# A change to a kernel

A Trainium2 kernel in raw Bass. Each change is traced through the code before it is run; then its result is given, and at the end why.

## The inputs

The reference program's inputs, by name, type and shape:

~~~text
x: float32 [2, 512, 256]
ctx_1024: float32 [2, 1024, 256]
mask_BxS2_if0: int32 [2, 1024]
g_xattn: float32 [4]
g_ffn: float32 [4]
L0_xattn_Wk: float32 [256, 256]
L0_xattn_bk: float32 [256]
L0_xattn_Wv: float32 [256, 256]
L0_xattn_bv: float32 [256]
L0_xattn_Wq: float32 [256, 256]
L0_xattn_bq: float32 [256]
L0_xattn_Woff: float32 [80, 256]
L0_xattn_boff: float32 [80]
L0_xattn_Wo: float32 [256, 256]
L0_xattn_bo: float32 [256]
L0_ffn_rhs: float32 [256, 256]
L1_xattn_Wq: float32 [16, 256, 8]
L1_xattn_Wk: float32 [16, 256, 8]
L1_xattn_Wv: float32 [16, 256, 8]
L1_xattn_Wo: float32 [128, 256]
L1_ffn_Wg: float32 [256, 8]
L1_ffn_bg: float32 [8]
L1_ffn_W1: float32 [8, 256, 1024]
L1_ffn_W2: float32 [8, 1024, 256]
L2_xattn_Wq: float32 [256, 256]
L2_xattn_bq: float32 [256]
L2_xattn_Wk: float32 [256, 256]
L2_xattn_bk: float32 [256]
L2_xattn_Wv: float32 [256, 256]
L2_xattn_bv: float32 [256]
L2_xattn_Wo: float32 [256, 256]
L2_xattn_bo: float32 [256]
L2_ffn_w1_w: float32 [1024, 256]
L2_ffn_w1_s: float32 [1024]
L2_ffn_w2_w: float32 [1024, 256]
L2_ffn_w2_s: float32 [1024]
L2_ffn_h1_w: float32 [1024, 1024]
L2_ffn_h1_s: float32 [1024]
L2_ffn_h2_w: float32 [1024, 1024]
L2_ffn_h2_s: float32 [1024]
L2_ffn_w3_w: float32 [256, 1024]
L2_ffn_w3_s: float32 [256]
L3_xattn_Wq: float32 [256, 32]
L3_xattn_bq: float32 [32]
L3_xattn_Wk: float32 [256, 32]
L3_xattn_bk: float32 [32]
L3_xattn_Wv: float32 [256, 32]
L3_xattn_bv: float32 [32]
L3_xattn_Wo: float32 [32, 256]
L3_xattn_bo: float32 [256]
L3_ffn_W_r: float32 [256, 256]
L3_ffn_W_k: float32 [256, 256]
L3_ffn_W_v: float32 [256, 256]
L3_ffn_mu_r: float32 [256]
L3_ffn_mu_k: float32 [256]
~~~

## The kernel

This version passes the check below. Parts that the changes do not touch are left out, as marked.

~~~python
from contextlib import ExitStack
import concourse.bass as bass
from concourse import mybir
F32 = mybir.dt.float32
BF16 = mybir.dt.bfloat16
F32R = mybir.dt.float32r
I32 = mybir.dt.int32
ALU = mybir.AluOpType
ACT = mybir.ActivationFunctionType
AX = mybir.AxisListType
P = 128
D = 256
DC = D // P
B = 2
S = 512
M = 1024
T = B * S
NT = T // P
QT = S // P
CT = B * M
NCT = CT // P
CH = 512
# ... lines 23 to 30 left out
ROWS = M + S + 8
ATT = {1: (16, 8, 256 ** -0.5), 2: (16, 16, 0.25), 3: (8, 4, 1.0 / float(32.0 ** 0.5))}
HG = 2
KT = M // P
PARTS = 2
PROD = 3
HALF_P = P // HG
# ... lines 38 to 40 left out
NGROUPS = {l: B * ATT[l][0] // HG for l in ATT}
GROUP0 = {l: sum(NGROUPS[i] for i in range(1, l)) for l in range(1, 5)}
EW = {l: ATT[l][0] * ATT[l][1] for l in ATT}
EC = {l: max(1, EW[l] // P) for l in ATT}
PREP0 = {l: sum(EC[i] * CT // CH for i in range(1, l)) for l in range(1, 5)}
QCH0 = {l: sum(EC[i] * T // CH for i in range(1, l)) for l in range(1, 5)}
GEN_STEPS = M // WIN - 1
# ... lines 48 to 54 left out
def chunk_of(k):
    l = next(l for l in ATT if k < PREP0[l + 1])
    j = k - PREP0[l]
    return l, min(P, EW[l]), j // (CT // CH), j % (CT // CH)
# ... lines 59 to 80 left out
PBUFS = 4
KCHUNKS = PREP0[4]
PREP_BANKS = (2, 3, 4, 5)
VW = sum(EW.values())
V0 = {l: sum(EW[i] for i in range(1, l)) for l in ATT}
# ... lines 86 to 92 left out
KV_FIRST = QT + 2
KV_SEQ = [b * KT + i for b in range(B) for i in (0, KT - 1, *range(1, QT + 1))] + [b * KT + i for b in range(B) for i in range(QT + 1, KT - 1)]
assert KCHUNKS == 2 * NT == NCT
# ... lines 96 to 193 left out
def build(nc, io):
    with ExitStack() as ctx:
# ... lines 196 to 203 left out
        kparts = {l: nc.dram_tensor(f"kparts{l}", [ATT[l][0] * ATT[l][1], PROD, CT], F32).ap() for l in ATT}
        qparts = {l: nc.dram_tensor(f"qparts{l}", [ATT[l][0] * ATT[l][1], PROD, T], F32).ap() for l in ATT}
# ... lines 206 to 210 left out
        with nc.sbuf_tensor("ctxT", [P, DC, CT], F32) as ctxT:
            pass
        g_x = [sb(f"g_x{i}", [P, DC, T], F32R) for i in range(2)]
        scan_buf = [ctxT[:, i // 2, i % 2 * GC:(i % 2 + 1) * GC] for i in range(GLU_RAW)]
        scan_bits = ctxT[:, 1, GC:2 * GC].bitcast(I32)
# ... lines 216 to 220 left out
        before = sb("before", [P, P], BF16)
# ... lines 222 to 230 left out
        with nc.sbuf_tensor("arena", [P, ARENA], F32) as arena:
# ... lines 232 to 258 left out
        for l in ATT:
            e = ATT[l][0] * ATT[l][1]
# ... lines 261 to 265 left out
        vaug = {l: sb(f"vaug{l}", [P, NCT, ATT[l][0], ATT[l][1] + 1]) for l in ATT}
# ... lines 267 to 269 left out
        ld_w0, ld_bkv, ld_q0, ld_prep, ld_small, ld_late = (sem(n) for n in (
            "ld_w0", "ld_bkv", "ld_q0", "ld_prep", "ld_small", "ld_late"))
        ld_x = [sem(f"ld_x{b}") for b in range(B)]
        ld_ctx = [sem(f"ld_ctx{b}") for b in range(B)]
        consts_ready, tanh_ready = sem("consts_ready"), sem("tanh_ready")
        kv0_mm, kv0_ready = sem("kv0_mm"), sem("kv0_ready")
        table_written = [sem(f"table_written{i}") for i in range(4)]
# ... lines 277 to 281 left out
        prod_ready, prod_used, u_ready = (sem(n) for n in ("prod_ready", "prod_used", "u_ready"))
# ... lines 283 to 322 left out
        a_wk = {l: r.take([DC, EW[l]]) for l in ATT}
        a_wv = r.take([DC, VW])
        a_bk = {l: r.take([EC[l]]) for l in (2, 3)}
# ... lines 326 to 333 left out
        a_maskc, a_mpart = r.take([B, M // P]), r.take([B])
# ... lines 335 to 414 left out
        def table_dmas(n):
            return sum(1 + (KV_SEQ[i] % KT == KT - 1) for i in range(n % 4, n + 1, 4))
# ... lines 417 to 430 left out
            def link(self, ins):
                self.n += 1
                ins.then_inc(self.s, 1)
                self.eng.wait_ge(self.s, self.n)
        def bc(ap, shape):
            return ap.to_broadcast(shape)
        def by_row(prod):
            return prod.rearrange("p j e -> p (j e)").rearrange("p (e j) -> p e j", j=WIN)
        def expert_part(eng, e, part):
            i, half = e % MOE_BUFS, part % 2
            if part < 2:
                eng.dma_start(mw1[i][:, half], io["w1"][e][half * P:(half + 1) * P, :]).then_inc(unit_w[i], 16)
            else:
                fs = slice(half * FM // 2, (half + 1) * FM // 2)
                eng.dma_start(mw2[i][:, fs], io["w2"][e].rearrange("(c p) n -> p c n", p=P)[:, fs]).then_inc(unit_w[i], 16)
        def expert_load(eng, e):
            for part in range(4):
                expert_part(eng, e, part)
        def glu_first_load(eng, i):
            if i < 4:
                eng.dma_start(gsc[:, i], io[("s1", "s2", "sh1", "sh2")[i]]).then_inc(glu_ld, 16)
            elif i == 4:
                eng.dma_start(gs3, io["s3"].partition_broadcast(P)).then_inc(glu_ld, 16)
            else:
                glu_chunk_load(eng, i - 5)
        def glu_chunk_load(eng, n):
            eng.dma_start(g_raw[n % GLU_RAW], io["glu_w"][GLU_ORDER[n]]).then_inc(glu_raw[n % GLU_RAW], 16)
        @block.sync
        def _(sp):
            def ld(dst, src, s):
                sp.dma_start(dst, src).then_inc(s, 16)
            def rows(a):
                return a.rearrange("(c p) n -> p c n", p=P)
            def spread(a, n=P):
                return a.partition_broadcast(n)
            x_in, ctx_in = io["x"].rearrange("(t p) d -> p t d", p=P), rows(io["ctxT"])
            ld(x[:, 0:QT], x_in[:, 0:QT], ld_x[0])
            ld(a_w0kv, rows(io["w0kv"]), ld_w0)
            ld(ctxT[:, :, 0:3 * P], ctx_in[:, :, 0:3 * P], ld_w0)
            ld(ctxT[:, :, M - P:M], ctx_in[:, :, M - P:M], ld_w0)
            ld(a_bkv, spread(io["b0kv"]), ld_bkv)
            ld(a_w0q, rows(io["w0q"]), ld_q0)
            ld(a_bq0T, io["b0qT"], ld_q0)
            ld(a_woff, rows(io["woff"]), ld_q0)
# ... lines 475 to 489 stand in the diff
                               ap=[[2 * D, P], [2 * D, WIN], [1, D]])
            def window_load(n, t, col):
                if n >= NWIN:
                    sp.wait_ge(prod_ready, n - NWIN + 1)
                sp.dma_start(a_win[n % NWIN], window(t, col, 0)).then_inc(win_ld[n % NWIN], 16)
            for t in range(NT):
                last = t // QT * KV_FIRST + t % QT + 2
                for n in range(max(0, last - 3), last + 1):
                    sp.wait_ge(table_written[n % 4], 16 * table_dmas(n))
# ... lines 499 to 504 stand in the diff
                with sp.If(uncovered):
                    if col == 0 and tiles[0] == 0:
                        for b in range(B):
                            sp.dma_start(kv_table[b, BACK + M:BACK + M + S, :], kv_table[b, BACK:BACK + S, :]).then_inc(table_written[0], 16)
                        sp.wait_ge(table_written[0], 16 * (table_dmas(NCT - 4) + B))
                    for t in tiles:
                        with sp.Fori(1, M // WIN) as s:
                            sp.wait_ge(gen_used, s + (col * NT + t) * GEN_STEPS)
                            sp.dma_start(gwin, window(t, col, s)).then_inc(gen_ld, 16)
            def late_loads(l):
                n = min(EW[l], P)
                ld(w[l]["q"][:], rows(io[f"wq{l}"]), ld_late)
                ld(w[l]["o"][:], io[f"wo{l}"].rearrange("(c p) n -> p c n", p=n), ld_late)
                if l > 1:
                    ld(w[l]["bq"][:], io[f"bq{l}"], ld_late)
                    ld(w[l]["bv"][:], io[f"bv{l}"], ld_late)
                    ld(w[l]["bo"][:], io[f"bo{l}"].rearrange("(o n) -> o n", o=1), ld_late)
            general_windows(0, range(QT))
            for t in range(2):
                window_load(NT + t, t, 1)
            for n in range(NCT - 4, NCT):
                sp.wait_ge(table_written[n % 4], 16 * table_dmas(n))
            ld(i8w, io["i8rhsT"].rearrange("(c p) n -> p c n", p=P), i8_w)
            ld(wo0[:], rows(io["w0o"]), ld_late)
            ld(bo0[:], io["b0o"].rearrange("(o n) -> o n", o=1), ld_late)
            for t in range(2, QT):
                window_load(NT + t, t, 1)
                late_loads(t - 1)
            general_windows(0, range(QT, NT))
            for t in range(QT, NT):
                window_load(NT + t, t, 1)
                if t == QT:
                    late_loads(3)
            general_windows(1, range(NT))
            def load_rows(l, g, dst, src, cols):
                H, dh, _ = ATT[l]
                gi, h0 = GROUP0[l] + g, (g % (H // HG)) * HG
                for i in range(HG):
                    head = src[(h0 + i) * dh:(h0 + i + 1) * dh, :, cols].rearrange("d c t -> (d c) t")
                    at = i * HALF_P + SHIFT_ROWS
                    sp.dma_start(dst[i][at:at + PROD * dh].bitcast(F32), head).then_inc(kq_ld[gi % KQ_BUFS], 16)
            def keys_load(l, g):
                gi, b = GROUP0[l] + g, g // (ATT[l][0] // HG)
                if g < KQ_BUFS:
                    sp.wait_ge(kq_clear, cleared(l, g) if g else cleared(l, 0) - 1)
                else:
                    sp.wait_ge(st_mm, KT * (gi - KQ_BUFS + 1))
                load_rows(l, g, [Kc[gi % KQ_BUFS]] * HG, kparts[l], slice(b * M, (b + 1) * M))
            def queries_load(l, g):
                gi, b = GROUP0[l] + g, g // (ATT[l][0] // HG)
# ... lines 555 to 558 left out
                k = QCH0[l] + g % (ATT[l][0] // HG) * HG * ATT[l][1] // P * 2 + b
# ... lines 560 to 588 left out
            def moe_loads():
                sp.wait_ge(x_ready, 3 * NT)
                ld(wg, rows(io["wg"]), moe_small)
                ld(bg, spread(io["bg"]), moe_small)
                sp.wait_ge(slots_zeroed, 32)
                sp.wait_ge(scattered, 16 * NT)
                for e in range(E_MOE):
                    ld(unit_in[0:SUB, e], unit_rows(slot_in, e), unit_x[min(e, 1)])
# ... lines 597 to 608 left out
                with sp.If(over):
                    for j in range(OVER):
# ... lines 611 to 613 left out
                        sp.dma_start(mw1[0], io["w1"][bass.ds(e, 1)].rearrange("o (c p) n -> p (o c) n", p=P)).then_inc(over_w, 16)
                        sp.dma_start(mw2[0], io["w2"][bass.ds(e, 1)].rearrange("o (c p) n -> p (o c) n", p=P)).then_inc(over_w, 16)
# ... lines 616 to 624 left out
            def mix_loads():
                sp.wait_ge(x_ready, 7 * NT)
                for dst, n in ((mwr, "w_r"), (mwk, "w_k"), (mwv, "w_v")):
                    ld(dst, rows(io[n]), fin_ld)
                ld(mmu[:, 0], io["mu_r"], fin_ld)
                ld(mmu[:, 1], io["mu_k"], fin_ld)
# ... lines 631 to 643 left out
            for t in range(NT):
                sp.wait_ge(x_ready, 8 * NT - NT + t + 1)
                sp.dma_start(io["out"][t * P:(t + 1) * P, :], x[:, t, :]).then_inc(stored, 16)
            sp.wait_ge(stored, 16 * NT)
        @block.gpsimd
        def _(pool):
# ... lines 650 to 658 left out
            for l in ATT:
                pool.memset(vaug[l][:].rearrange("p t h e -> p (t h) e")[:, :, ATT[l][1]], 1.0).then_inc(ones_rows, 1)
# ... lines 661 to 715 left out
            pool.wait_ge(prepv_mm, NCT)
            keys_ones(1, 0).then_inc(kq_clear, 1)
            inverse_deviation(1)
            for l in ATT:
# ... lines 720 to 741 left out
        def _(act):
# ... lines 743 to 745 left out
                    c, h = i % 2, i // 2
                    act.wait_ge(xnT_mm, LN_AT[stage] * 4 + i + 1)
                    act.activation(xnT[:, c, h * CH:(h + 1) * CH], bank[i], ACT.Copy).then_inc(xnT_ready, 1)
            def ctx_evac(l, width):
                n, ec = min(P, width), max(1, width // P)
                for i in range(2 * ec):
                    c, h = i % ec, i // ec
                    act.wait_ge(ctxT_mm, CTX_BANKS0[l] + i + 1)
                    act.activation(xnT[0:n, c, h * CH:(h + 1) * CH], bank[i][0:n, :], ACT.Copy).then_inc(ctxT_ready, 1)
            def kv0_store(n):
                b, i = KV_SEQ[n] // KT, KV_SEQ[n] % KT
                act.wait_ge(kv0_ready, n + 1)
                src = a_kv0[n % 4]
                act.dma_start(kv_table[b, BACK + i * P:BACK + (i + 1) * P, :], src).then_inc(table_written[n % 4], 16)
                if i == KT - 1:
                    act.dma_start(kv_table[b, 0:BACK, :], src[P - BACK:P]).then_inc(table_written[n % 4], 16)
            def kv0_copy(n):
                act.wait_ge(kv0_mm, n + 1)
                act.wait_ge(table_written[n % 4], 16 * table_dmas(n - 4))
                act.activation(a_kv0[n % 4], bank[4 + n % 2], ACT.Copy).then_inc(kv0_ready, 1)
            def tokens0_evac(b):
                for c in range(DC):
                    act.wait_ge(xnT_mm, DC * b + c + 1)
                    act.activation(xnT[:, c, b * CH:(b + 1) * CH], bank[LN0_BANKS[b][c]], ACT.Copy).then_inc(xnT_ready, 1)
            def queries0_evac(b):
                for c in range(DC):
                    act.wait_ge(qT0_mm, DC * b + c + 1)
                    act.activation(a_qT0[:, c, b * CH:(b + 1) * CH], bank[QT0_BANKS[b][c]], ACT.Identity, bias=a_bq0T[:, c:c + 1]).then_inc(qT0_ready, 1)
            def query_rows(b):
                for i in range(b * QT // 2, (b + 1) * QT // 2):
                    act.wait_ge(q0_mm, i + 1)
                    act.activation(a_q0[:, 2 * i:2 * i + 2, :].rearrange("p t d -> p (t d)"), bank[QT_BANKS[i]], ACT.Copy).then_inc(q0_ready, 1)
            def row_weights(t):
                for j in range(WIN):
                    ins = act.activation(a_W[:, t, :, j], a_u[:, t, :], ACT.Abs, scale=-1.0, bias=a_pos[:, t, j:j + 1])
                ch.link(ins)
                act.activation(a_W[:, t], a_W[:, t], ACT.Relu, scale=-1.0, bias=onesf[:, 0:1]).then_inc(w_ready, 1)
            tokens0_evac(0)
            for n in range(3):
                kv0_store(n)
            act.wait_ge(ld_q0, 16 * 3)
            queries0_evac(0)
            kv0_store(3)
            query_rows(0)
# ... lines 790 to 807 stand in the diff
            for n in (10, 12, 14):
                row_weights(n // 2 - 1)
                kv0_copy(n)
                kv0_store(n)
                kv0_copy(n + 1)
                kv0_store(n + 1)
            act.wait_ge(sub0_ready, 1)
            act.activation(a_sc[:, 0:QT], a_sc[:, 0:QT], ACT.Exp, scale=0.5 * HD0 ** -0.5).then_inc(exp0_ready, 1)
            row_weights(NT - 1)
            act.wait_ge(ld_small, 16 * 4)
            act.activation(tgx[:], gx[:], ACT.Tanh).then_inc(tanh_ready, 1)
            act.activation(tgf[:], gf[:], ACT.Tanh).then_inc(tanh_ready, 1)
            act.wait_ge(ld_prep, 16 * 6)
            act.wait_ge(ones_rows, 3)
            def store_parts(k):
                l, n, c, q = chunk_of(k)
                parts, rows = a_parts[k % PBUFS][0:n].bitcast(F32), kparts[l][c * P:c * P + n, :, q * CH:(q + 1) * CH]
                act.wait_ge(prepk_lo, k + 1)
                act.dma_start(rows[:, 0:PARTS], parts).then_inc(prep_st[k % PBUFS], 16)
                act.dma_start(rows[:, PARTS], parts[:, 0]).then_inc(prep_st[k % PBUFS], 16)
            def prepare(k):
                l, n, c, q = chunk_of(k)
                if k > STORE_LAG - 1:
                    store_parts(k - STORE_LAG)
                act.wait_ge(prepk_mm, k + 1)
                if k >= PBUFS:
                    act.wait_ge(prep_st[k % PBUFS], 16 * PARTS * (k // PBUFS))
                src, dst = bank[PREP_BANKS[k % 4]][0:n, :], a_parts[k % PBUFS][0:n, 0]
                if l == 1:
                    ins = act.activation(dst, src, ACT.Copy)
                else:
                    ins = act.activation(dst, src, ACT.Identity, bias=a_bk[l][0:n, c:c + 1])
                ins.then_inc(prepk_hi, 1)
                act.wait_ge(prepv_mm, k + 1)
                for l in ATT:
                    ins = act.activation(vaug[l][:, k, :, 0:ATT[l][1]], bank[QT_BANKS[k % 4]][:, V0[l]:V0[l] + EW[l]].rearrange("p (h d) -> p h d", h=ATT[l][0]), ACT.Copy)
                ins.then_inc(prepv_evac, 1)
            for k in range(KCHUNKS):
                prepare(k)
                if k == 5:
                    act.wait_ge(sub0_ready, 2)
                    act.activation(a_sc[:, QT:], a_sc[:, QT:], ACT.Exp, scale=0.5 * HD0 ** -0.5).then_inc(exp0_ready, 1)
            for k in range(KCHUNKS - STORE_LAG, KCHUNKS):
                store_parts(k)
# ... lines 852 to 864 left out
            def q_store(l, k, i):
                n, j = min(P, EW[l]), k - QCH0[l]
                c, q = j // 2, j % 2
                act.wait_ge(qp_lo if i else qp_hi, k + 1)
                rows, copies = qparts[l][c * P:c * P + n, :, q * CH:(q + 1) * CH], 1 if i else PARTS
                act.dma_start(rows[:, PARTS:] if i else rows[:, 0:PARTS],
                              bc(qph[k % 2][i][0:n].bitcast(F32).unsqueeze(1), [n, copies, CH])).then_inc(qp_st[k % 2], 16)
            def attention(l):
                H, dh, scale = ATT[l]
                n = min(P, EW[l])
# ... lines 875 to 924 left out
            act.wait_ge(prepv_mm, NCT + 1)
# ... lines 926 to 936 left out
            def scan_loads(first, last):
                for n in range(first, min(last, GLU_CHUNKS)):
                    if n >= GLU_RAW:
                        act.wait_ge(scan_done, n - GLU_RAW + 1)
                    act.dma_start(scan_buf[n % GLU_RAW], io["glu_w"][n]).then_inc(glu_raw[n % GLU_RAW], 16)
# ... lines 942 to 977 left out
        def _(pe):
# ... lines 979 to 1003 left out
            def kv0_products(first, last):
                for n in range(first, last):
                    t = KV_SEQ[n]
                    if t not in KV_EARLY:
                        pe.wait_ge(ld_ctx[t // KT], 16)
                    if n >= 2:
                        pe.wait_ge(kv0_ready, n - 1)
                    for c in range(DC):
                        ins = pe.matmul(bank[4 + n % 2], ctxT[:, c, t * P:(t + 1) * P], a_w0kv[:, c, :], start=(c == 0), stop=(c == DC - 1 and n < KV_FIRST))
                    if n >= KV_FIRST:
                        ins = pe.matmul(bank[4 + n % 2], onesf[0:1, :], a_bkv[0:1, :], start=False, stop=True)
                    ins.then_inc(kv0_mm, 1)
            def tokens0(b):
                for t in range(b * QT, (b + 1) * QT):
                    pe.wait_ge(xn_ready, t + 1)
                    for c in range(DC):
                        ins = pe.transpose(bank[LN0_BANKS[b][c]][:, t % QT * P:(t % QT + 1) * P], xn[:, t, c * P:(c + 1) * P], ident[:])
                        if t % QT == QT - 1:
                            ins.then_inc(xnT_mm, 1)
            def queries0(b):
                pe.wait_ge(xnT_ready, DC * (b + 1))
                for c in range(DC):
                    for i in range(DC):
                        ins = pe.matmul(bank[QT0_BANKS[b][c]], a_w0q[:, i, c * P:(c + 1) * P], xnT[:, i, b * CH:(b + 1) * CH], start=(i == 0), stop=(i == DC - 1))
                    ins.then_inc(qT0_mm, 1)
            def query_rows(b):
                pe.wait_ge(qT0_ready, DC * (b + 1))
                for t in range(b * QT, (b + 1) * QT):
                    for c in range(DC):
                        ins = pe.transpose(q0_bank(t)[:, c * P:(c + 1) * P], a_qT0[:, c, t * P:(t + 1) * P], ident[:])
                    if t % 2:
                        ins.then_inc(q0_mm, 1)
            def offsets(b):
                for t in range(b * QT, (b + 1) * QT):
                    o = bank[2 + b][:, (t % QT) * HK:(t % QT + 1) * HK]
                    for i in range(DC):
                        ins = pe.matmul(o, a_qT0[:, i, t * P:(t + 1) * P], a_woff[:, i, :], start=(i == 0), stop=(i == DC - 1))
                    ins.then_inc(off_mm, 1)
            pe.wait_ge(consts_ready, 1)
            hold_clock(CTX_HOLD, 3)
            pe.wait_ge(consts_ready, 2)
            pe.wait_ge(ld_w0, 16 * 3)
            kv0_products(0, 1)
            tokens0(0)
            kv0_products(1, 3)
            pe.wait_ge(ld_q0, 16 * 3)
            queries0(0)
            kv0_products(3, 4)
            query_rows(0)
            tokens0(1)
            pe.wait_ge(sum_ready, 1)
            pe.matmul(bank[3][:, 0:B], onesf[:], a_mpart, start=True, stop=True).then_inc(sum_mm, 1)
            offsets(0)
            kv0_products(4, 5)
            pe.wait_ge(q0_ready, QT // 2)
# ... lines 1059 to 1068 stand in the diff
            ins.then_inc(sum_mm, 1)
            kv0_products(12, NCT)
            pe.wait_ge(q0_ready, NT // 2)
            pe.wait_ge(ld_prep, 16 * 6)
            pe.wait_ge(flag_ready, 1)
            for k in range(KCHUNKS):
                l, n, c, q = chunk_of(k)
                if k == 2:
                    pe.wait_ge(kv0_ready, NCT)
                if k >= 4:
                    pe.wait_ge(prepk_lo, k - 3)
                for i in range(DC):
                    ins = pe.matmul(bank[PREP_BANKS[k % 4]][0:n, :], a_wk[l][:, i, c * P:c * P + n], ctxT[:, i, q * CH:(q + 1) * CH], start=(i == 0), stop=(i == DC - 1))
                ins.then_inc(prepk_mm, 1)
                if k >= 4:
                    pe.wait_ge(prepv_evac, k - 3)
                for i in range(DC):
                    ins = pe.matmul(bank[QT_BANKS[k % 4]][:, 0:VW], ctxT[:, i, k * P:(k + 1) * P], a_wv[:, i, :], start=(i == 0), stop=(i == DC - 1))
                ins.then_inc(prepv_mm, 1)
            pe.wait_ge(ld_late, 16 * LATE_LOADS)
            pe.wait_ge(prepk_lo, KCHUNKS)
            pe.wait_ge(prepv_evac, NCT)
            transposes(ctx0, ctxT_mm, 0, D, ctxn_ready, NT)
            project_out(0, wo0, D, bo0[:], 0)
            pe.wait_ge(i8_wq, 1)
            for c in range(DC):
                for i in range(DC):
                    ins = pe.transpose(bank[c][:, 0:D // 2].bitcast(BF16)[:, i * P:(i + 1) * P], i8wq[:, i, c * P:(c + 1) * P], identb[:])
                ins.then_inc(i8_tr, 1)
            pe.wait_ge(x_ready, NT)
            for i in range(DC):
                ins = pe.matmul(bank[4][:, i * P:(i + 1) * P], bc(i8wsc[:, i:i + 1], [P, P]), ident[:], start=True, stop=True)
            ins.then_inc(i8_bc, 1)
            for t in range(NT):
                pe.wait_ge(i8_xq, t + 1)
                if t == 0:
                    pe.wait_ge(i8_qT, DC)
                for c in range(DC):
                    ins = pe.transpose(bank[(t // QT) * DC + c][:, 0:CH // 2].bitcast(BF16)[:, (t % QT) * P:(t % QT + 1) * P], i8xq[:, t, c * P:(c + 1) * P], identb[:])
                    if t % QT == QT - 1:
                        ins.then_inc(i8_tr, 1)
            for t in range(NT):
                if t % QT == 0:
                    pe.wait_ge(i8_qT, DC + 1 + (t // QT + 1) * DC)
# ... lines 1113 to 1119 left out
            def attention(l):
                H, dh, _ = ATT[l]
                n = min(P, EW[l])
# ... lines 1123 to 1147 left out
                def row_max(u, place):
                    g, hh, qt, half = u // HALVES, u % HG, u // (2 * HG) % QT, u // HG % 2
                    gi, rows = GROUP0[l] + g, slice(hh * HALF_P, (hh + 1) * HALF_P)
# ... lines 1151 to 1155 left out
                    pe.matmul(bank[TURN_BANKS[place % 3]], Qc[gi % KQ_BUFS][rows, hh, qt * P:(qt + 1) * P], Kc[gi % KQ_BUFS][rows, half * CH:(half + 1) * CH],
                              start=True, stop=True).then_inc(max_mm, 1)
                def hold_bank(place):
                    pe.wait_ge(*bank_read(place))
                    rows = slice(place % 3 % HG * HALF_P, (place % 3 % HG + 1) * HALF_P)
                    pe.matmul(bank[TURN_BANKS[place % 3]], identb[rows], bc(identb[rows].unsqueeze(1), [HALF_P, CH // P, P]), start=True, stop=True)
# ... lines 1162 to 1166 left out
                def score(g, kt):
# ... lines 1168 to 1175 left out
                    for hh in range(HG):
                        rows = slice(hh * HALF_P, (hh + 1) * HALF_P)
                        ins = pe.matmul(st_bank[sl % 2][:, hh, :], Kc[gi % KQ_BUFS][rows, kt * P:(kt + 1) * P], Qc[gi % KQ_BUFS][rows, hh, :], start=True, stop=True)
# ... lines 1179 to 1222 left out
                if l == 1:
                    pe.wait_ge(prepv_evac, NCT)
# ... lines 1225 to 1269 left out
            pe.wait_ge(prepv_evac, NCT + 1)
# ... lines 1271 to 1426 left out
        def _(dve):
# ... lines 1428 to 1469 left out
            def kv0_rows(first, last):
                for n in range(first, last):
                    dve.wait_ge(kv0_mm, n + 1)
                    if n >= 4:
                        dve.wait_ge(table_written[n % 4], 16 * table_dmas(n - 4))
# ... lines 1475 to 1480 left out
            dve.wait_ge(ld_bkv, 16)
            kv0_rows(0, 1)
            wrap = a_W[:, 4].rearrange("p a j -> p (a j)")[:, 0:NT * WIN]
            dve.tensor_scalar(wrap, a_pos.rearrange("p t j -> p (t j)"), 0.0, float(M), ALU.is_lt, ALU.mult)
            ch.link(dve.tensor_copy(a_loc, a_ipos[:, NT * WIN:]))
            ch.link(dve.tensor_tensor(a_pos.rearrange("p t j -> p (t j)"), a_pos.rearrange("p t j -> p (t j)"), wrap, ALU.add))
            kv0_rows(1, 2)
            first_statistics(1)
            kv0_rows(2, 3)
            normalise_batch(0, 1)
            dve.wait_ge(ld_small, 16 * 4)
            ch.link(dve.tensor_scalar(a_maskc, a_maskc.bitcast(I32), -1.0, 1.0, ALU.mult, ALU.add))
            dve.tensor_reduce(a_mpart, a_maskc, AX.X, ALU.add).then_inc(sum_ready, 1)
            kv0_rows(3, 4)
            dve.wait_ge(sum_mm, 1)
            dve.tensor_scalar(a_msum, bank[3][:, 0:B], -1.0, None, ALU.add).then_inc(sum_ready, 1)
            dve.wait_ge(sum_ready, 2)
            ch.link(dve.reciprocal(a_rlen, a_msum))
            half = QT * HK
            points = [bank[2 + b][:, 0:half] for b in range(B)]
            steps_ps = [bank[3 - b][:, 0:half] for b in range(B)]
            steps_sb = [a_t.rearrange("p t k -> p (t k)")[:, b * half:(b + 1) * half] for b in range(B)]
            def by_tile(v):
                return v.rearrange("p (t k) -> p t k", t=QT)
            def locations(b):
                return bc(a_loc[:, b * QT:(b + 1) * QT].unsqueeze(2), [P, QT, HK])
            def sample_mod(b):
                us, ps, ts, length = points[b], steps_ps[b], steps_sb[b], a_msum[:, b:b + 1]
                dve.wait_ge(off_mm, QT * (b + 1))
                ch.link(dve.tensor_tensor(by_tile(us), by_tile(us), bc(a_boff.unsqueeze(1), [P, QT, HK]), ALU.add))
                ch.link(dve.tensor_tensor(us, us, a_ref[:, 0:half], ALU.add))
                ch.link(dve.tensor_tensor(by_tile(us), by_tile(us), locations(b), ALU.add))
                ch.link(dve.tensor_scalar(ps, us, a_rlen[:, b:b + 1], MAGIC, ALU.mult, ALU.add))
                ch.link(dve.tensor_scalar(ts, ps, -MAGIC, length, ALU.add, ALU.mult))
                ch.link(dve.tensor_tensor(us, us, ts, ALU.subtract))
            def sample_points(b):
                us, ts, length = points[b], steps_sb[b], a_msum[:, b:b + 1]
                ch.link(dve.tensor_scalar(ts, us, length, 0.0, ALU.mult, ALU.is_lt))
                ch.link(dve.scalar_tensor_tensor(us, ts, length, us, ALU.mult, ALU.add))
                ch.link(dve.tensor_scalar(us, us, 1.0 / float(M - 1), 2.0, ALU.mult, ALU.mult))
                ch.link(dve.tensor_scalar(us, us, -1.0, 1.0, ALU.add, ALU.add))
                ch.link(dve.tensor_scalar(us, us, float(M), -1.0, ALU.mult, ALU.add))
                dve.tensor_scalar(a_u[:, b * QT:(b + 1) * QT].rearrange("p t k -> p (t k)"), us, 0.5, None, ALU.mult).then_inc(u_ready, 1)
            def coverage(b):
                us, ts = points[b], steps_sb[b]
                ch.link(dve.scalar_tensor_tensor(by_tile(us), by_tile(us), 0.5, locations(b), ALU.mult, ALU.subtract))
                ch.link(dve.tensor_scalar(ts, us, float(M // 2 - BACK), float(-M), ALU.is_ge, ALU.mult))
                ch.link(dve.scalar_tensor_tensor(us, us, float(BACK), ts, ALU.add, ALU.add))
                ch.link(dve.tensor_scalar(ts, us, 0.0, None, ALU.is_ge))
                ch.link(dve.scalar_tensor_tensor(us, us, float(WIN - 1), ts, ALU.is_le, ALU.mult))
# ... lines 1531 to 1540 stand in the diff
                return a.rearrange("p (h k) j -> p h k j", h=H0)
            S_hj = [v.rearrange("p j h -> p (j h)").rearrange("p (h j) -> p h j", h=H0) for v in a_S]
            def rest(k):
                l, n, c, q = chunk_of(k)
                dve.wait_ge(prepk_hi, k + 1)
                src, (hi, lo) = bank[PREP_BANKS[k % 4]][0:n, :], (a_parts[k % PBUFS][0:n, i] for i in range(PARTS))
                if l == 1:
                    ins = dve.tensor_tensor(lo, src, hi.bitcast(F32), ALU.subtract)
                else:
                    ins = dve.scalar_tensor_tensor(lo, src, a_bk[l][0:n, c:c + 1], hi.bitcast(F32), ALU.add, ALU.subtract)
                ins.then_inc(prepk_lo, 1)
            gen_links = [0]
            def general(col, tiles, use):
                for i in range(4):
                    dve.wait_ge(table_written[i], 16 * table_dmas(NCT - 4 + i))
                if col == 0 and tiles[0] == 0:
                    dve.sem_inc(gen_used, 1)
                for t in tiles:
                    def link(ins):
                        gen_links[0] += 1
                        ins.then_inc(gen_chain, 1)
                        dve.wait_ge(gen_chain, gen_links[0])
                    link(dve.tensor_copy(a_gpos, a_pos[:, t, :]))
                    first = gen_links[0]
                    with dve.Fori(1, M // WIN) as s:
                        done = [0]
                        def step(ins):
                            done[0] += 1
                            ins.then_inc(gen_chain, 1)
                            dve.wait_ge(gen_chain, (s - 1) * GEN_LINKS + (first + done[0]))
                        step(dve.tensor_scalar(a_gpos, a_gpos, float(WIN), None, ALU.add))
                        step(dve.tensor_scalar(a_gwrap, a_gpos, float(M), float(-M), ALU.is_ge, ALU.mult))
                        step(dve.tensor_tensor(a_gpos, a_gpos, a_gwrap, ALU.add))
                        step(dve.tensor_tensor(a_gW, bc(a_u[:, t, :].unsqueeze(2), [P, HK, WIN]), bc(a_gpos.unsqueeze(1), [P, HK, WIN]), ALU.subtract))
                        step(dve.scalar_tensor_tensor(a_gW, a_gW, -1.0, a_gW, ALU.mult, ALU.min))
                        step(dve.tensor_scalar(a_gW, a_gW, 1.0, 0.0, ALU.add, ALU.max))
                        use(t, step, lambda: dve.wait_ge(gen_ld, s * 16 + 16 * (col * NT + t) * GEN_STEPS),
                            lambda ins: (ins.then_inc(gen_used, 1), dve.wait_ge(gen_used, s + ((col * NT + t) * GEN_STEPS + 1))))
                        assert done[0] == GEN_LINKS, done
                    gen_links[0] += GEN_STEPS * GEN_LINKS
            def more_scores(t, step, loaded, used):
                loaded()
                step(dve.tensor_tensor(gwin, gwin, bc(a_q0[:, t, :].unsqueeze(1), [P, WIN, D]), ALU.mult))
                used(scores0(gwin, S_hj[2]))
# ... lines 1585 to 1603 left out
            def weigh(t):
                if t == 0:
                    dve.wait_ge(kv0_mm, NCT)
# ... lines 1607 to 1609 left out
                                         bc(a_sc[:, t, :].rearrange("p (h k) -> p h k", h=H0).unsqueeze(3), [P, H0, NK, WIN]), ALU.mult)
            def window_weights(t):
                if t >= 3:
                    dve.wait_ge(prod_ready, NT + t - 2)
                dve.tensor_reduce(a_A[t % 3], tmp_hjk, AX.X, ALU.add).then_inc(attw_ready, 1)
            def turn(n, uncovered):
                if n in (QT + 1, NT + 1):
                    b = n // NT
                    if uncovered:
                        general(0, range(b * QT, (b + 1) * QT), more_scores)
                    ch.link(dve.tensor_reduce(a_mx[:, rows_b[b]], sc[:, rows_b[b]], AX.X, ALU.max))
                    dve.tensor_tensor(sc[:, rows_b[b]], sc[:, rows_b[b]], each_sample(a_mx, b), ALU.subtract).then_inc(sub0_ready, 1)
                if n in (QT + 2, NT + 2):
                    b = n // NT
                    ch.link(dve.scalar_tensor_tensor(sc[:, rows_b[b]], sc[:, rows_b[b]], 0.5, each_sample(a_sm, b), ALU.mult, ALU.mult))
                weighed = n - QT - 2
                if 0 <= weighed < NT:
                    last = weigh(weighed)
                if 1 <= n <= NT:
                    last = weigh_scores(n - 1)
                if n == 2 * NT - 2:
                    dve.wait_ge(ctxn_ready, n - NT)
                    dve.sem_inc(prod_used, 1)
                elif 1 <= n < 2 * NT - 2:
                    last.then_inc(prod_used, 1)
                dve.wait_ge(prod_ready, n + 1)
                if n < NT:
                    scored = scores0(a_prod[n % 2], S_hj[n % 2])
                    if n == 0:
                        ch.link(scored)
                else:
                    dve.tensor_reduce(ctx0[:, n - NT, :], by_row(a_prod[n % 2]), AX.X, ALU.add).then_inc(ctxn_ready, 1)
                if 1 <= n < 2 * NT - 2:
                    dve.wait_ge(prod_used, n)
                if 1 <= n <= NT:
                    ch.link(dve.tensor_reduce(a_sc[:, n - 1, :], a_tmp, AX.X, ALU.add))
                if 0 <= weighed < NT:
                    window_weights(weighed)
                if n < len(RESTS):
                    for k in range(sum(RESTS[:n]), sum(RESTS[:n + 1])):
                        rest(k)
                if n in (QT + 1, NT + 1):
                    b = n // NT
                    dve.wait_ge(exp0_ready, b + 1)
# ... lines 1654 to 1664 stand in the diff
            dve.wait_ge(sum_mm, 2)
            dve.tensor_scalar(flag_i[:, 0:1], bank[0][0:1, 0:1], float(P * NT * HK) - 0.5, None, ALU.is_lt)
            dve.tensor_scalar(flag_i[:, 1:2], bank[0][0:1, 0:1], float(P * NT * HK) - 0.5, None, ALU.is_ge).then_inc(flag_ready, 1)
            dve.wait_ge(flag_ready, 1)
            some_uncovered, all_covered = (dve.value_load(flag_i[0:1, i:i + 1], min_val=0, max_val=1) for i in range(2))
            links = ch.n
            with dve.If(all_covered):
                for n in range(FLAG_AT + 1, 2 * NT):
                    turn(n, False)
            links_covered = ch.n
            ch.n = links
            with dve.If(some_uncovered):
                for n in range(FLAG_AT + 1, 2 * NT):
                    turn(n, True)
                dve.wait_ge(ctxn_ready, NT)
                general(1, range(NT), more_context)
            assert ch.n == links_covered
            dve.wait_ge(ctxn_ready, NT)
            dve.sem_inc(ctxn_ready, NT)
            dve.wait_ge(i8_w, 16)
            ch.link(dve.tensor_reduce(i8wsc, i8w, AX.X, ALU.max, apply_absolute_value=True))
            ch.link(dve.tensor_scalar(i8wsc, i8wsc, 1e-12, 1.0 / 127.0, ALU.max, ALU.mult))
            ch.link(dve.reciprocal(i8wr, i8wsc))
            for i in range(DC):
                ch.link(dve.tensor_scalar(i8w[:, i], i8w[:, i], i8wr[:, i:i + 1], MAGIC, ALU.mult, ALU.add))
                ch.link(dve.tensor_scalar(i8w[:, i], i8w[:, i], -MAGIC, 127.0, ALU.add, ALU.min))
                ins = dve.tensor_scalar(i8wq[:, i], i8w[:, i], -127.0, None, ALU.max)
            ins.then_inc(i8_wq, 2)
            dve.wait_ge(tanh_ready, 2)
            add_out(0, tgx[:, 0:1])
            normalise(1)
            dve.wait_ge(xn_ready, 2 * NT)
            ch.link(dve.tensor_reduce(i8xsc, xn[:], AX.X, ALU.max, apply_absolute_value=True))
            ch.link(dve.tensor_scalar(i8xsc, i8xsc, 1e-12, 1.0 / 127.0, ALU.max, ALU.mult))
            ch.link(dve.reciprocal(i8xr, i8xsc))
            for t in range(NT):
                ins = dve.tensor_scalar(xn[:, t], xn[:, t], i8xr[:, t:t + 1], MAGIC, ALU.mult, ALU.add)
            ch.link(ins)
            ch.link(dve.tensor_scalar(xn[:], xn[:], -MAGIC, 127.0, ALU.add, ALU.min))
            for t in range(NT):
                dve.tensor_scalar(i8xq[:, t], xn[:, t], -127.0, None, ALU.max).then_inc(i8_xq, 1)
            dve.wait_ge(i8_qT, DC + 1)
            dve.wait_ge(i8_xq, NT)
            for t in range(NT):
# ... lines 1709 to 1713 left out
            def attention(l):
                H, dh, _ = ATT[l]
                n = min(P, EW[l])
# ... lines 1717 to 1726 left out
                if l == 1:
                    dve.wait_ge(prepv_evac, NCT)
# ... lines 1729 to 1987 left out
def kernel(**inputs):
# ... lines 1989 to 2000 left out
    arrays = {
        "b0qT": cols(a["L0_xattn_bq"]),
        "x": a["x"].reshape(T, D), "ctxT": a["ctx_1024"].reshape(CT, D).T, "mask": a["mask_BxS2_if0"],
# ... lines 2004 to 2008 left out
        "wv": cat(heads(a["L1_xattn_Wv"]), a["L2_xattn_Wv"], a["L3_xattn_Wv"]), "wo1": a["L1_xattn_Wo"],
# ... lines 2010 to 2014 left out
    for l in (2, 3):
        p = f"L{l}_xattn_"
        arrays |= {f"wq{l}": a[p + "Wq"], f"wk{l}": a[p + "Wk"], f"wo{l}": a[p + "Wo"], f"bq{l}": cols(a[p + "bq"]),
                   f"bk{l}": cols(a[p + "bk"]), f"bv{l}": cols(a[p + "bv"]), f"bo{l}": a[p + "bo"]}
    nc = _bacc.Bacc("TRN2", target_bir_lowering=False, num_devices=1)
    io, feed = {}, {}
    for name, v in arrays.items():
        feed[f"in_{name}"] = _np.ascontiguousarray(v)
        io[name] = nc.dram_tensor(f"in_{name}", feed[f"in_{name}"].shape, _mybir.dt.from_np(feed[f"in_{name}"].dtype), kind="ExternalInput").ap()
    io["out"] = nc.dram_tensor("out_0", (T, D), F32, kind="ExternalOutput").ap()
    build(nc, io)
    got = _run(nc, [feed], core_ids=[0]).results[0]["out_0"]
    return _np.asarray(got).reshape(B, S, D)
~~~

## The check

Each version is built for the chip and then run in the instruction-level simulator with its race detector on. The run must end, and the outputs must be finite and agree with the reference within bounds. A version can fail by a data race, a semaphore race, a deadlock, NaN or inf, wrong values, a read of memory that it has not written, or a refusal by the build. The simulator fills memory that was never written with NaN and refuses most reads of bytes that still belong to an earlier tile.

## Change 1, to the kernel above

~~~diff
--- before.py
+++ after.py
@@ -475,15 +475,9 @@
             ld(x[:, QT:], x_in[:, QT:], ld_x[1])
             ld(a_maskc.bitcast(I32), io["mask"].rearrange("b (p c) -> p b c", p=P), ld_small)
             ld(a_boff, spread(io["boff"]), ld_small)
-            ld(ctxT[:, :, 3 * P:M - P], ctx_in[:, :, 3 * P:M - P], ld_ctx[0])
-            ld(ctxT[:, :, M:2 * M], ctx_in[:, :, M:2 * M], ld_ctx[1])
             ld(gx[:], spread(io["g_xattn"]), ld_small)
             ld(gf[:], spread(io["g_ffn"]), ld_small)
-            for l in ATT:
-                ld(a_wk[l], rows(io[f"wk{l}"]), ld_prep)
-            ld(a_wv, rows(io["wv"]), ld_prep)
-            for l in (2, 3):
-                ld(a_bk[l][0:min(EW[l], P)], io[f"bk{l}"], ld_prep)
+            ld(ctxT[:, :, 3 * P:M - P], ctx_in[:, :, 3 * P:M - P], ld_ctx[0])
             def window(t, col, shift):
                 b, i = t // QT, t % QT
                 return bass.AP(tensor=kv_table.tensor, offset=kv_table.offset + (b * ROWS + i * P) * 2 * D + col * D + shift * WIN * 2 * D,
@@ -499,6 +493,14 @@
                 if t == NWIN - 1:
                     sp.wait_ge(qT0_mm, B * DC)
                 window_load(t, t, 0)
+                if t == 1:
+                    ld(ctxT[:, :, M:2 * M], ctx_in[:, :, M:2 * M], ld_ctx[1])
+                if t == QT - 1:
+                    for l in ATT:
+                        ld(a_wk[l], rows(io[f"wk{l}"]), ld_prep)
+                    ld(a_wv, rows(io["wv"]), ld_prep)
+                    for l in (2, 3):
+                        ld(a_bk[l][0:min(EW[l], P)], io[f"bk{l}"], ld_prep)
             sp.wait_ge(flag_ready, 1)
             uncovered = sp.value_load(flag_i[0:1, 0:1], min_val=0, max_val=1)
             def general_windows(col, tiles):
@@ -790,18 +792,15 @@
             tokens0_evac(1)
             kv0_store(4)
             queries0_evac(1)
+            act.wait_ge(u_ready, 1)
+            row_weights(0)
             kv0_store(5)
             query_rows(1)
-            act.wait_ge(u_ready, 1)
-            for t in range(QT):
-                row_weights(t)
             act.wait_ge(kv0_ready, KV_FIRST)
-            kv0_copy(6)
-            kv0_copy(7)
-            kv0_store(6)
-            kv0_copy(8)
-            kv0_store(7)
-            kv0_store(8)
+            for n in range(3):
+                kv0_copy(KV_FIRST + n)
+                kv0_store(KV_FIRST + n)
+                row_weights(1 + n)
             kv0_copy(9)
             kv0_store(9)
             act.wait_ge(u_ready, 2)
@@ -1059,10 +1058,11 @@
             queries0(1)
             kv0_products(5, 6)
             query_rows(1)
+            pe.wait_ge(ld_bkv, 16)
+            kv0_products(6, 7)
             pe.wait_ge(u_ready, 1)
             offsets(1)
-            pe.wait_ge(ld_bkv, 16)
-            kv0_products(6, 12)
+            kv0_products(7, 12)
             pe.wait_ge(sum_ready, 3)
             for b in range(B):
                 ins = pe.matmul(bank[0][0:1, 0:1], onesf[:, 0:1], a_cov[:, b:b + 1], start=(b == 0), stop=(b == B - 1))
@@ -1531,10 +1531,10 @@
                 ins = dve.tensor_reduce(a_cov[:, b:b + 1], us, AX.X, ALU.add)
                 if b == B - 1:
                     ins.then_inc(sum_ready, 1)
+            sample_mod(0)
             kv0_rows(4, 5)
-            sample_mod(0)
+            sample_points(0)
             kv0_rows(5, 6)
-            sample_points(0)
             def scores0(prod, S_out):
                 return dve.tensor_reduce(S_out.rearrange("p h j -> p j h"), prod.rearrange("p j (h d) -> p j h d", h=H0), AX.X, ALU.add)
             def hkj(a):
@@ -1654,11 +1654,11 @@
                     ch.link(dve.tensor_reduce(a_sm[:, rows_b[b]], sc[:, rows_b[b]], AX.X, ALU.add))
                     ch.link(dve.reciprocal(a_sm[:, rows_b[b]], a_sm[:, rows_b[b]]))
             turn(0, None)
-            coverage(0)
             turn(1, None)
             sample_mod(1)
             turn(2, None)
             sample_points(1)
+            coverage(0)
             turn(3, None)
             coverage(1)
             turn(QT, None)
~~~

### Trace

1. Hunks in order.
- sync, load list: the `ld_ctx[1]` load of `ctxT[:, :, M:2*M]` and the six `ld_prep` loads leave the early list. The `ld_ctx[0]` load moves behind `gx`, `gf`.
- sync, window loop: `ld_ctx[1]` is issued after `window_load(1)`, the `ld_prep` loads after `window_load(3)`.
- scalar: `row_weights(0)` moves before `kv0_store(5)` and `query_rows(1)`; rows 1 to 3 interleave with `kv0_copy`/`kv0_store` of 6 to 8.
- tensor: `kv0_products(6, 7)` moves before the `u_ready` wait and `offsets(1)`.
- vector: `sample_mod(0)` goes before `kv0_rows(4, 5)`, and `sample_points(0)` before `kv0_rows(5, 6)`.
- vector: `coverage(0)` moves from after `turn(0)` to after `sample_points(1)`. It touches bank 2, `steps_sb[0]` and `a_cov`.

2. Load counts. `ld_small` still receives mask, boff, gx, gf: 4, matching `16 * 4`. `ld_prep` receives three wk, one wv, two bk: 6, matching `16 * 6`. Each `ld_ctx` semaphore still gets one load. The destinations are the same and were written even earlier before, so nothing new is overwritten. Closed.

3. Can the late `ld_ctx[1]` close a cycle? With QT = 4 and KV_FIRST = 6, `KV_SEQ` is 0,7,1,2,3,4, 8,15,9,10,11,12, 5,6,13,14. `window_load(1)` has `last = 3`, so it needs stores 0 to 3, from tiles 0, 7, 1, 2, whose columns come with `ld_w0`. If NWIN is 2, `qT0_mm` 4 is also awaited there; it comes from `queries0(1)`, ahead of `kv0_products(6, 7)` on the tensor queue. Products 4 and 5 read tiles 3 and 4 under `ld_ctx[0]`, issued before the loop. Product 6 (tile 8) is the first to need `ld_ctx[1]`. No cycle.

4. Does late `ld_prep` wait for something behind it? `window_load(3)` needs stores 2 to 5, and perhaps an early `prod_ready`. Store 5 needs `kv0_ready` 6 from `kv0_rows(5, 6)`, which needs `sample_points(0)` and product 5. The tensor wait on `ld_prep` stands after product 15. No dependency runs from the preparation loop back to store 5. Closed.

5. Scalar queue. `act.wait_ge(u_ready, 1)` now precedes `query_rows(1)`. The first increment is the last line of `sample_points(0)`, which needs `off_mm` 4 and `kv0_rows(4, 5)`. `offsets(0)` precedes product 4, and product 4 waits `kv0_ready` 3. None of these needs scalar's `query_rows(1)`. Tensor's `query_rows(1)` needs `qT0_ready` 4, and `queries0_evac(1)` runs before the new wait. Closed.

Trips n = 0, 1, 2 run `kv0_copy` 6, 7, 8 and `row_weights` 1, 2, 3. Copy 6 waits `kv0_mm` 7 and `table_written[2]` at 16; copy 7 waits `kv0_mm` 8; copy 8 waits 9. Product 8 waits `kv0_ready` 7, which copy 6 supplies. `act.wait_ge(kv0_ready, KV_FIRST)` keeps vector's increments 1 to 6 apart from scalar's later ones. All rows 0 to 3 are made once and in order.

6. Tensor. Product 6 writes bank 4 after `kv0_ready` 5, so vector has read product 4 out of bank 4. The `onesf`/`a_bkv` operand is covered by the moved `ld_bkv` wait. `offsets(1)` still follows `u_ready` 1, so bank 3, which `sample_mod(0)` used as `steps_ps[0]`, is free. Product 7 (bank 5) waits `kv0_ready` 6. No bank collision.

7. Vector, first move. `sample_mod(0)` touches banks 2 and 3, `kv0_rows(4, 5)` bank 4. `kv0_rows(5, 6)` needs `kv0_mm` 6, and product 5 needs `kv0_ready` 4 and `queries0(1)`, beside `ld_ctx[0]`. Closed.

8. Vector, `coverage(0)`. Does bank 2 still hold the points of batch 0? `points[b] = bank[2 + b]` gives bank 2 for batch 0. `steps_ps = [bank[3 - b]...]` gives bank 2 for batch 1. `sample_mod(1)` runs `tensor_scalar(ps, us, a_rlen[:, b:b + 1], MAGIC, ALU.mult, ALU.add)` into that same `bank[2][:, 0:half]`. Before the change `coverage(0)` had read it; now it reads quotients plus MAGIC. The value is wrong, though ordered: `sample_mod(1)` waits `off_mm` 8, which follows tensor's `u_ready` 1 wait, and the later operations are linked by `ch.link`.

9. What follows from it? If MAGIC is the usual rounding constant near 1.26e7 (its line is left out), `us * 0.5 - loc` is in the millions. Minus M plus BACK leaves it far above WIN - 1, so `is_le` gives 0. `a_cov[:, 0]` becomes 0 and the sum in bank 0 falls below `P * NT * HK - 0.5`. `flag_i[:, 0]` becomes 1 and the uncovered branch runs. The weights come from `a_u`, written by `sample_points(0)` before the overwrite, so no sampled value is damaged. The fault changes the route.

10. Is the uncovered route exact? It visits shifts 1 to M / WIN - 1 and computes `max(0, 1 - |u - pos|)`, the same weight as `row_weights`. For positions already covered by window 0 it adds zeros. Window 0 and the other shifts are disjoint runs of WIN rows. With WIN 8 and BACK 5 the last row is 384 + 127 + 1016 + 7 = 1534, inside ROWS = 1544, and the wrapped rows are filled by the kv_table copy. The copy's source rows, tiles 0 to 3 of both batches, were awaited by the window loop, which reaches n = 11.

11. Can that route hang? Vector increments `gen_used` once after all table stores; sync waits `s + (col*NT+t)*GEN_STEPS`, met at 1 for s = 1, then advanced by each `used`. Sync reaches `general_windows(0, range(QT, NT))` after loads 8 to 11. Load 11 needs `prod_ready` 12 - NWIN, at most 10 for NWIN ≥ 2, while vector stands at turn 9. Pool's gating lines are left out, but no cycle shows.

12. One weak point: vector waits `table_written[0]` at `16 * table_dmas(12)` = 64, while sync adds 32 for its two copies, unordered with store 12. Sync's increments could meet that wait early. Sync itself waits for 96 before loading, so data stays right, but a semaphore check could object on this route.

13. Is `a_cov[:, 0]` ordered before the tensor reads it? It is written before `coverage(1)` on vector, whose reduction posts `sum_ready` 3, with linked operations between. Bank 2 is next written after `flag_ready`. Closed.

14. Forecast. The riskiest access is `coverage(0)` reading bank 2 after `sample_mod(1)`. It falsifies the coverage count but only selects the slower general route, and `a_u` keeps the weights exact. A pass is somewhat likelier than not; the main threat is the `table_written[0]` semaphore on that route, then left-out lines of the route.

Verdict before the run: it passes the check (chance of passing: 56 in 100).

### Result

The version failed with a semaphore race.

~~~text
SemaphoreRace: DVE (I-12379) waits for semaphore $117 table_written0 >= 64, which can be met by SP (I-130) (incremented it to 64) and also by Activation (I-1955) (incremented it to 96): on hardware the wait may pass after either.
~~~

## Trying a fix

Step 8 found the overwritten points, step 9 the false uncovered flag, and step 12 the race: DVE's wait for `table_written0` >= 64 can be met by SP's 64 or Activation's 96. Misplaced `coverage(0)` is the fault; it must precede `sample_mod(1)`, which overwrites bank 2.

~~~diff
--- before.py
+++ after.py
@@ -1656,8 +1656,8 @@
             turn(0, None)
             turn(1, None)
+            coverage(0)
             sample_mod(1)
             turn(2, None)
             sample_points(1)
-            coverage(0)
             turn(3, None)
             coverage(1)
~~~

`coverage(0)` now reads the points of batch 0 before bank 2 takes the quotients of batch 1, yet still runs one turn later than in the passing kernel. The count should again choose the covered route, so SP's two table copies are not issued. No semaphore count changes. The remaining risk is a second fault that the wrong route hid, in the moved loads or left-out lines; a pass is likely. Chance of passing: 88 in 100.

The patched version passed the check.

The pass shows that the printed check finds no fault once `coverage(0)` stands before `sample_mod(1)`; it was not run on a chip. The patch cures the false flag and gives up part of the delay of `coverage(0)`, which is still one turn later than before. It leaves the pair in the uncovered branch unordered: an input with truly uncovered points could still meet it. A mend there is a wait for store 12 ahead of sync's two copies. That the covered branch ran is likely, not shown.

## Why change 1 failed

Two rules decide the case. A bank that serves as scratch for the other batch must be read before that batch first writes it. And an increment that a wait for at least a count did not count, but that could meet it in place of one it counted, must be ordered after that wait or after the increments it counted; sync's copies are ordered after neither. The passing kernel holds the same copies and wait, but there `coverage(0)` ran before the overwrite, so the branch was likely not taken.

On a chip, not run, the code shows no harm from this pair to sync's loads: sync loads `gwin` only after 96, the full sum, and after `gen_used`, which follows vector's other three waits.

The trace in hindsight. Step 12 found the exact pair and numbers, but left them as a doubt: "Sync itself waits for 96 before loading, so data stays right, but a semaphore check could object on this route." Step 14 called this the main threat and still forecast a pass, though the check states outright that "a semaphore race" fails a version, whether or not the data stays right. Step 9 had already concluded that the uncovered branch runs. The sync loop's last trip, with `last` 11, shows store 12 unwaited when the copies are issued, so both orders were open. Step 14 should therefore have ranked this above a pass.

Step 8's finding, the read of overwritten bank 2, holds: moving only that call let the patched version pass, which agrees with step 9. Step 10 argues that the outputs of the general route would have stayed within bounds. Step 10 used 8 for WIN and 5 for BACK, whose definitions are not printed.

To carry over. When moved code can flip a flag that guards a branch, check the semaphores inside the newly entered branch: if a second engine increments one that others wait on for less than the full sum, and its increments could meet the wait in place of those that the waiter means, they must be ordered after the wait or after those, even where the data is protected otherwise. Mending the flag alone leaves such a pair in the branch.
